# A change to a kernel

A Trainium2 kernel in raw Bass. Each change is traced through the code before it is run; then its result is given, and at the end why.

## The inputs

The reference program's inputs, by name, type and shape:

~~~text
L0_attn_x: float32 [2, 2048, 256]
L0_attn_w_attn: float32 [256, 768]
L0_attn_w_proj: float32 [256, 256]
L0_attn_lambda_q1: float32 [8]
L0_attn_lambda_q2: float32 [8]
L0_attn_lambda_k1: float32 [8]
L0_attn_lambda_k2: float32 [8]
L0_attn_gamma: float32 [16]
L0_ffn_gate_w: float32 [8, 256]
L0_ffn_beta: float32 [8]
L0_ffn_gate_proj_w: float32 [8, 256, 512]
L0_ffn_up_proj_w: float32 [8, 256, 512]
L0_ffn_down_proj_w: float32 [8, 512, 256]
L0_ffn_shared_gate_w: float32 [1, 256, 512]
L0_ffn_shared_up_w: float32 [1, 256, 512]
L0_ffn_shared_down_w: float32 [1, 512, 256]
L1_attn_in_proj_w: float32 [1024, 256]
L1_attn_conv_w: float32 [512, 1, 4]
L1_attn_conv_b: float32 [512]
L1_attn_x_proj_w: float32 [48, 512]
L1_attn_dt_proj_w: float32 [512, 16]
L1_attn_dt_proj_b: float32 [512]
L1_attn_A_log: float32 [512, 16]
L1_attn_D_skip: float32 [512]
L1_attn_out_proj_w: float32 [256, 512]
L1_ffn_k0: bool [512, 1024]
L1_ffn_k1: bool [1024, 1024]
L1_ffn_k2: bool [1024, 256]
L1_ffn_s0: float32 []
L1_ffn_s1: float32 []
L1_ffn_s2: float32 []
~~~

## The kernel

This version passes the check below. Parts that the changes do not touch are left out, as marked.

~~~python
import numpy as np
import concourse.bass as bass
from concourse import mybir
from contextlib import ExitStack
F32 = mybir.dt.float32
BF16 = mybir.dt.bfloat16
F16 = mybir.dt.float16
U32 = mybir.dt.uint32
U8 = mybir.dt.uint8
ACT = mybir.ActivationFunctionType
ALU = mybir.AluOpType
AX = mybir.AxisListType
P = 128
BATCH, T, D = 2, 2048, 256
N = BATCH * T
BLK = 512
NBLK = N // BLK
BPB = T // BLK
# ... lines 19 to 26 left out
CREDIT = 1
# ... lines 28 to 34 left out
CT = DI // P
NS = 16
NTAP = 4
# ... lines 38 to 49 left out
    def __init__(self, eng, sem, per_turn=0):
        self.eng, self.sem, self.per, self.n, self.base = eng, sem, per_turn, 0, 0
# ... lines 52 to 63 left out
def phase_norm_qkv(nc, io, keep, dram):
    with ExitStack() as ctx:
        sb = lambda name, shape, dt=F32: ctx.enter_context(nc.sbuf_tensor(name, shape, dt))
        ps = lambda name, shape, dt=F32: ctx.enter_context(nc.psum_tensor(name, shape, dt))
        sems = []
        sem = lambda name: credited(ctx, nc, sems, name)
# ... lines 70 to 79 left out
        before = sb("before", [P, P])
# ... lines 81 to 136 left out
        consts = sem("a_consts")
# ... lines 138 to 155 left out
        def _(sp):
# ... lines 157 to 163 left out
            def stores(b, q):
                blk = b * BPB + q
# ... lines 166 to 172 left out
            with sp.Fori(0, BATCH) as b:
                with sp.Fori(0, BPB) as q:
                    blk = b * BPB + q
# ... lines 176 to 191 left out
        def _(pool):
# ... lines 193 to 205 left out
            pool.affine_select(out=before[:], in_=before[:], compare_op=ALU.is_gt, fill=0.0, base=0,
                               pattern=[[1, P]], channel_multiplier=-1).then_inc(consts, 1)
# ... lines 208 to 217 left out
        def _(dve):
# ... lines 219 to 223 left out
            with dve.Fori(0, NBLK) as blk:
# ... lines 225 to 233 left out
                dve.tensor_scalar(rstd[:], mv[:, :, 1], EPS, None, ALU.add).then_inc(stats_ready, 1)
# ... lines 235 to 246 left out
                c.after(dve.tensor_tensor(sel[:], psL[:], beta[:].unsqueeze(1).to_broadcast([P, TPB, E]), ALU.add))
# ... lines 248 to 263 left out
                c.after(dve.tensor_tensor(both[:], hot[:, 0], hot[:, 1], ALU.add))
                for j in range(TPB):
                    ins = dve.tensor_tensor(seen[:, j + 1], seen[:, j], both[:, j], ALU.add)
# ... lines 267 to 280 left out
                c.after(dve.tensor_tensor(place[:], psK[:], region[:].unsqueeze(1).to_broadcast([P, TPB, E]), ALU.add))
# ... lines 282 to 287 left out
                c.after(dve.tensor_reduce(picked[:].rearrange("p w k j -> p (w k j)"),
                                          pick[:].rearrange("p w k j e -> p (w k j) e"), AX.X, ALU.add))
# ... lines 290 to 303 left out
            c.mark(dve.tensor_tensor(tail_f[:], count[:], region[:], ALU.add))
# ... lines 305 to 308 left out
            c.after(dve.tensor_reduce(tiles[:], wide[:, :, 0:NT], AX.X, ALU.add))
# ... lines 310 to 313 left out
            c.after(dve.tensor_reduce(ends[:], wide2[:, :, 0:E], AX.X, ALU.add))
            c.after(dve.tensor_tensor(starts[:], ends[:], tiles[:], ALU.subtract))
            c.after(dve.scalar_tensor_tensor(out=shift[:], in0=starts[:], scalar=-float(P), in1=region[:],
                                             op0=ALU.mult, op1=ALU.add))
# ... lines 318 to 323 left out
            c.after(dve.tensor_reduce(table_f[:, 0, NT:TT], wide2[:].rearrange("p e t -> p t e"), AX.X, ALU.add))
            c.after(dve.scalar_tensor_tensor(out=wide2[:], in0=routed, scalar=float(P),
                                             in1=shift[:].unsqueeze(2).to_broadcast([P, E, RT]),
                                             op0=ALU.mult, op1=ALU.add))
            c.after(dve.tensor_tensor(wide2[:], wide[:], wide2[:], ALU.mult))
            c.mark(dve.tensor_reduce(table_f[:, 1, NT:TT], wide2[:].rearrange("p e t -> p t e"), AX.X, ALU.add))
            c.mark(dve.memset(table_f[:, 0, 0:NT], float(E)))
            c.mark(dve.tensor_scalar(table_f[:, 1, 0:NT], iota_m, float(E * REG), None, ALU.add))
# ... lines 332 to 336 left out
            c.after(dve.tensor_reduce(yshift[:], pickall, AX.X, ALU.add))
            c.after(dve.tensor_tensor(yslot_f[:], keep["slot"][:].rearrange("p b k -> p (b k)"), yshift[:],
                                      ALU.subtract))
            c.after(dve.tensor_scalar(keep["yslot"][:].rearrange("p b k -> p (b k)"), yslot_f[:], float(N), None,
                                      ALU.add))
        @block.scalar
        def _(act):
# ... lines 344 to 351 left out
            act.copy(gateT[:].rearrange("p k e -> p (k e)"), psL[:, 0:KD, :].rearrange("p k e -> p (k e)"))\
               .then_inc(gateT_ready, 1)
            with act.Fori(0, BATCH) as b:
                with act.Fori(0, BPB) as q:
                    blk = b * BPB + q
# ... lines 357 to 361 left out
                    for k in range(KD):
                        ins = act.copy(xnT[:, k], psT[:, k])
# ... lines 364 to 374 left out
                    act.copy(keep["v"][:, b, :, bass.ds(q * TPB, TPB), :].rearrange("p h j d -> p j h d"),
                             psV[:].rearrange("p j (h d) -> p j h d", h=HEADS)).then_inc(v_free, 1)
        @block.tensor
        def _(pe):
            pe.wait_ge(w_in, 48 + CREDIT)
            pe.wait_ge(consts, 1 + CREDIT)
# ... lines 381 to 423 left out
def phase_experts(nc, io, keep, dram):
    with ExitStack() as ctx:
        sb = lambda name, shape, dt=F32: ctx.enter_context(nc.sbuf_tensor(name, shape, dt))
        ps = lambda name, shape, dt=F32: ctx.enter_context(nc.psum_tensor(name, shape, dt))
        sems = []
        sem = lambda name: credited(ctx, nc, sems, name)
# ... lines 430 to 444 left out
        gu_done, sg_ready, h_ready = sem("m_gu_done"), sem("m_sg_ready"), sem("m_h_ready")
# ... lines 446 to 486 left out
        def _(act):
            def step(i, s):
                if known(i, 0):
                    act.wait_ge(gu_done, i + 1 + CREDIT)
                    if known(i, 2):
                        act.wait_ge(h_ready, i - 1 + CREDIT)
                    act.activation(sg[:, s], psG[:, s], ACT.Silu).then_inc(sg_ready, 1)
                if known(i - 1, 0):
# ... lines 495 to 497 left out
                    act.copy(hT[:, 1 - s].rearrange("p m t -> p (m t)"), psH[:, 1 - s].rearrange("p m t -> p (m t)"))\
# ... lines 499 to 501 left out
        def _(dve):
            def step(i, s):
# ... lines 504 to 508 left out
                if known(i, 0):
# ... lines 510 to 512 left out
                    dve.tensor_tensor(h[:, s], sg[:, s], psU[:, s], ALU.mult).then_inc(h_ready, 1)
# ... lines 514 to 520 left out
        def _(pe):
# ... lines 522 to 529 left out
            def step(i, s):
                if known(i, 0):
                    e = pe.value_load(at(keep["table"][0:1, 0], i), min_val=0, max_val=E)
                    pe.wait_ge(xT_ready, i + 1 + CREDIT)
                    if known(i, 2):
                        pe.wait_ge(h_ready, i - 1 + CREDIT)
# ... lines 536 to 551 left out
                if known(i - 1, 0):
                    pe.wait_ge(h_ready, i + CREDIT)
# ... lines 554 to 559 left out
def score_steps():
    out = []
    for c in range(BPB):
# ... lines 563 to 570 left out
def phase_attention(nc, io, keep, dram):
    with ExitStack() as ctx:
        sb = lambda name, shape, dt=F32: ctx.enter_context(nc.sbuf_tensor(name, shape, dt))
        ps = lambda name, shape, dt=F32: ctx.enter_context(nc.psum_tensor(name, shape, dt))
        sems = []
        sem = lambda name: credited(ctx, nc, sems, name)
        STEPS, ITEMS = score_steps(), max_items()
# ... lines 578 to 582 left out
        LAG = 4
# ... lines 584 to 588 left out
        LAST = [max(k for k, s in enumerate(STEPS) if s[0] == c) for c in range(BPB)]
# ... lines 590 to 597 left out
        pmax = sb("pmax", [P, 2, ST_T, BPB])
# ... lines 599 to 648 left out
        def place_items():
# ... lines 650 to 652 left out
            for x, cost in enumerate(costs):
                at = (done + cost / 2) / sum(costs) - AHEAD
                done += cost
                k, where = 0, (at if at >= 0 else at + 1) * sum(spans)
                while sum(spans[:k + 1]) < where:
# ... lines 658 to 663 left out
        START = [("max", 0, x) for x in range(NITEM)] + [("turn", 0, 0)]
        START += [("max", 1, x) for k in range(NSTEP) for x in EARLY[k]]
        def fills_at(g):
# ... lines 667 to 674 left out
            for m in (n - 1, n):
                for c in range(BPB):
# ... lines 677 to 679 left out
        FILLS = [fills_at(g) for g in range(END)]
        PLACE = {fill: at for at, fill in enumerate(START + [x for fills in FILLS for x in fills])}
        def freed(eng, fill):
            at = PLACE[fill]
# ... lines 684 to 687 left out
        def sums_at(g, lag):
            return [(m, c) for m in (g // NSTEP - 1, g // NSTEP) for c in range(BPB)
# ... lines 690 to 726 left out
        def _(pool):
# ... lines 728 to 779 left out
            for g in range(END):
# ... lines 781 to 787 left out
                for m, c in sums_at(g, POST):
                    if c == BPB - 1:
                        combine(m)
        @block.scalar
        def _(act):
# ... lines 793 to 800 left out
            def copy_sum(n, c):
                act.wait_ge(pv_done, NSTEP * n + LAST[c] + 1 + CREDIT)
                act.copy(ov[c % 2][:], psV[:]).then_inc(ov_ready, 1)
            def copy_fold(n, c):
                at = PLACE[("fold", n, c)]
# ... lines 806 to 808 left out
                act.copy(o[:, n % 2, TPB * c:TPB * c + TPB].rearrange("p i a d -> p (i a d)"),
                         psR[at % BANKS][:, 0:TPB * 2 * OC]).then_inc(ring_free[at % BANKS], 1)
            def copy_max(n):
                at = PLACE[("turn", n, 0)]
                act.wait_ge(ring_full, at + 1 + CREDIT)
                act.wait_ge(mpart_ready, n + CREDIT)
                act.copy(mT[:], psR[at % BANKS][0:2 * ST_T, 0:P]).then_inc(ring_free[at % BANKS], 1)
# ... lines 816 to 827 left out
        def _(dve):
# ... lines 829 to 832 left out
            lc.after(dve.tensor_reduce(lam_s[:], lam_w[:], AX.X, ALU.add))
            dve.wait_ge(lam_exp, 1 + CREDIT)
            lc.after(dve.tensor_tensor(lam[:, 0:1], lam_e[:, 0:1], lam_e[:, 1:2], ALU.subtract))
            dve.tensor_scalar(lam[:, 1:2], lam[:, 0:1], LAMBDA_INIT, None, ALU.add).then_inc(lam_ready, 1)
# ... lines 837 to 844 left out
            def take_max(n, x):
                a, i, ch, w = ITEMS[x]
                at = PLACE[("max", n, x)]
# ... lines 848 to 858 left out
            def weights(n):
                freed(dve, ("fold", n, BPB - 1))
# ... lines 861 to 871 left out
            for g in range(END):
                fills(FILLS[g])
                for n, c in sums_at(g, POST):
                    if c == BPB - 1:
                        weights(n)
        @block.tensor
        def _(pe):
            pe.wait_ge(masks, 7 + CREDIT)
            def take(fill):
                at = PLACE[fill]
# ... lines 882 to 899 left out
            def fold_sum(n, c):
                pe.wait_ge(ov_ready, BPB * n + c + 1 + CREDIT)
# ... lines 902 to 927 left out
            def value_products(g):
# ... lines 929 to 933 left out
                if st == 0:
                    pe.wait_ge(v_ready, n + 1 + CREDIT)
                    pe.wait_ge(ov_ready, BPB * n + c + CREDIT)
# ... lines 937 to 950 left out
def phase_project(nc, io, keep, dram):
    with ExitStack() as ctx:
        sb = lambda name, shape, dt=F32: ctx.enter_context(nc.sbuf_tensor(name, shape, dt))
        ps = lambda name, shape, dt=F32: ctx.enter_context(nc.psum_tensor(name, shape, dt))
        sems = []
        sem = lambda name: credited(ctx, nc, sems, name)
# ... lines 957 to 1028 left out
        def _(pool):
            pool.memset(pcarry[:], 0.0).then_inc(pool_set, 1)
            pool.wait_ge(pool_set, 1 + CREDIT)
            with pool.Fori(0, NBLK) as blk:
# ... lines 1033 to 1042 left out
                pool.tensor_tensor(xf[:], x[:], f[:], ALU.add).then_inc(xf_ready, 1)
        @block.scalar
        def _(act):
# ... lines 1046 to 1048 left out
            def copy_heads(n):
                act.wait_ge(yT_done, n + 1 + CREDIT)
                act.wait_ge(o_done, n + CREDIT)
                for k in range(KD):
                    ins = act.copy(yT[:, k], psT[:, k])
# ... lines 1054 to 1056 left out
            with act.Fori(0, NBLK) as blk:
# ... lines 1058 to 1063 left out
                for k in range(KD):
                    ins = act.copy(xnT[:, k], psN[:, k])
# ... lines 1066 to 1070 left out
        def _(dve):
# ... lines 1072 to 1080 left out
            def heads_of(n):
                m = n % NBLK
                b, q = m // BPB, m % BPB
# ... lines 1084 to 1086 left out
            def head_squares(n):
# ... lines 1088 to 1091 left out
                c.after(dve.tensor_reduce(ss[:], sq[:], AX.X, ALU.add))
                dve.tensor_scalar(var[:], ss[:], 1.0 / VD, EPS, ALU.mult, ALU.add).then_inc(var_ready, 1)
# ... lines 1094 to 1106 left out
            with dve.Fori(0, NBLK) as blk:
# ... lines 1108 to 1114 left out
                for k in range(2):
                    for j in range(TPB):
                        c.mark(dve.scalar_tensor_tensor(out=xf[:, j], in0=routed[:, k, j],
                                                        scalar=weight[:, k, j:j + 1], in1=xf[:, j],
                                                        op0=ALU.mult, op1=ALU.add))
# ... lines 1120 to 1123 left out
                dve.tensor_tensor(x1[:], psO[:], xf[:], ALU.add).then_inc(x1_ready, 1)
# ... lines 1125 to 1132 left out
                dve.tensor_scalar(vare[:], mv[:, :, 1], EPS, None, ALU.add).then_inc(vare_ready, 1)
# ... lines 1134 to 1168 left out
def phase_state_space(nc, io, keep, dram, out):
    with ExitStack() as ctx:
        sb = lambda name, shape, dt=F32: ctx.enter_context(nc.sbuf_tensor(name, shape, dt))
        ps = lambda name, shape, dt=F32: ctx.enter_context(nc.psum_tensor(name, shape, dt))
        sems = []
        sem = lambda name: credited(ctx, nc, sems, name)
# ... lines 1175 to 1177 left out
        UNITS = NS * CT
        LOADS = 25
        HALO = NTAP - 1
        PAIR = CT // 2
        SEG = NS * PAIR
        AR, HR, CR, LAG = 4, 3, 6, 2
# ... lines 1184 to 1187 left out
        conv_w = sb("conv_w", [P, CT, NTAP])
# ... lines 1189 to 1193 left out
        sgn = sb("sgn", [P, 3])
        mag = sb("mag", [P, 3])
        fac = sb("fac", [P, 4])
        w0 = sb("w0", [P, KD, F1], F16)
        w1 = sb("w1", [P, FT, F1], F16)
        w2 = sb("w2", [P, FT, D], F16)
        pick = sb("pick", [3 * 2 * NS, 2 * NS], BF16)
        xT = sb("xT_s", [P, KD, BLK])
        xh = sb("xh", [P, KD, BLK], F16)
        xl = sb("xl", [P, KD, BLK], F16)
        x1 = sb("x1_s", [P, TPB, D])
        xc = sb("xc", [P, CT, HALO + BLK])
        cv = sb("cv", [P, CT, BLK])
        sz = sb("sz", [P, 2, CT, BLK])
        xs = sb("xs", [P, 2, CT, BLK])
        xdt = sb("xdt", [RANK, BLK])
        bc = sb("bc", [3 * 2 * NS, 2, BLK], BF16)
        bc_rest = sb("bc_rest", [2 * NS, BLK])
        bc_mid = sb("bc_mid", [2 * NS, BLK], BF16)
        dt_ = sb("dt", [P, 2, CT, BLK])
        dtx = sb("dtx", [P, 2, CT, BLK])
        crep = sb("crep", [P, 2, BLK])
        a = sb("a", [P, AR, BLK])
        h = sb("h_d", [P, HR, BLK])
        hc = sb("hc", [P, CR, BLK])
        state = sb("state", [P, CT, NS])
        f1h = sb("f1h", [P, FT, BLK], F16)
        f1l = sb("f1l", [P, FT, BLK], F16)
# ... lines 1222 to 1227 stand in the diff
        w_dt = cv[:, 1, 0:CT * RANK].rearrange("p (c r) -> p c r", c=CT)
        k0 = f1l[:].rearrange("p k t -> p (k t)").bitcast(U8)[:, 0:2 * KD * F1].rearrange("p (k f) -> p k f", f=F1)
        k2 = f2l[:].rearrange("p k t -> p (k t)").bitcast(U8)[:, 0:FT * D].rearrange("p (k f) -> p k f", f=D)
        kd = f1h[:].rearrange("p (k f) t -> p k (f t)", k=4)[:, 0:KD]
        k1 = f2h[:].rearrange("p k t -> p (k t)").bitcast(U8).rearrange("p (k f) -> p k f", k=FT)
        psY = [ps(f"psYd{i}", [P, BLK]) for i in range(PAIR)]
        psU = [ps(f"psU{i}", [P, BLK]) for i in range(2)]
        psX = [ps(f"psX{i}", [P, BLK]) for i in range(2)]
        psW = [ps(f"psW{s}", [P, BLK]) for s in range(2)]
        weights = sem("d_weights")
        consts = sem("d_consts")
        wt_full = sem("d_wt_full")
        wt_free = sem("d_wt_free")
        a_exp_ready = sem("d_a_exp")
        wchain = sem("d_wchain")
        w_ready = sem("d_w_ready")
        x_in = sem("d_x_in")
        x1_in = sem("d_x1_in")
        xh_ready = sem("d_xh_ready")
        xl_ready = sem("d_xl_ready")
        full = [sem(f"d_full{s}") for s in range(2)]
# ... lines 1249 to 1254 stand in the diff
        bc_cut = sem("d_bc_cut")
        bc_ready = sem("d_bc_ready")
        xchain = sem("d_xchain")
        xs_ready = sem("d_xs_ready")
        ab_ready = sem("d_ab_ready")
        ex_ready = sem("d_ex_ready")
        ln_ready = sem("d_ln_ready")
        dt_ready = sem("d_dt_ready")
        dtx_ready = sem("d_dtx_ready")
        b_full = sem("d_b_full")
        c_full = sem("d_c_full")
        crep_ready = sem("d_crep_ready")
        u_ready = sem("d_u_ready")
        a_ready = sem("d_a_ready")
        h_ready = sem("d_h_ready")
        hc_ready = sem("d_hc_ready")
        y_added = sem("d_y_added")
        state_zero = sem("d_state_zero")
        high_ready = sem("d_high_ready")
        yg_ready = sem("d_yg_ready")
        ys_ready = sem("d_ys_ready")
        out_sent = sem("d_out_sent")
        block = ctx.enter_context(nc.Block())
        OPS = {"xz": KD, "xd": CT, "dt": 1, "l1": 2 * KD, "l2": 2 * FT, "l3": 4 * FT, "out": 2 * CT}
        INPUTS = [("xz", e) for e in range(ET)] + [("xd", 0)] + [("dt", c) for c in range(CT)]
        def pieces(blk):
            plan = [[] for _ in range(UNITS)]
            def put(kind, e, at, cuts):
                done = 0
                for n, count in enumerate(cuts):
                    plan[at + n].append((kind, e, done, done + count))
                    done += count
                assert done == OPS[kind]
            for f, at in enumerate((0, 2, 4, 6)):
                put("l1", f, at, [4])
            if blk:
                put("out", 0, 8, [2, 2, 2, 2])
            put("l1", 4, 9, [4])
            put("l1", 5, 12, [4])
            if blk:
                put("out", 1, 12, [2, 2, 2, 2])
            put("l1", 6, 14, [4])
            put("l1", 7, 17, [4])
            put("l2", 0, 18, [4, 4, 4, 4])
            for f in range(1, FT):
                put("l2", f, 18 + 4 * f, [6, 5, 5])
            put("l3", 0, 52, [6, 6, 5, 5, 5, 5])
            put("l3", 1, 58, [6, 6, 5, 5, 5, 5])
            if blk + 1 < NBLK:
# ... lines 1304 to 1312 stand in the diff
        PLAN = [pieces(blk) for blk in range(NBLK)]
        ITEMS = [(0, kind, e) for kind, e in INPUTS]
        for blk in range(NBLK):
            for t in range(UNITS):
                for kind, e, lo, hi in PLAN[blk][t]:
                    if lo == 0:
                        ahead = 1 if kind in ("xz", "xd", "dt") else -1 if kind == "out" else 0
                        ITEMS.append((blk + ahead, kind, e))
        ITEMS += [(NBLK - 1, "out", j) for j in range(2)]
        PLACE = {item: (n % 2, n // 2 + 1) for n, item in enumerate(ITEMS)}
        assert len(PLACE) == len(ITEMS)
        def weight_copies():
            got = []
            for k in range(KD):
                for half in range(2):
                    got.append((winT[:, k, half * BLK:(half + 1) * BLK], psW[len(got) % 2][:]))
            for c in range(CT):
                got.append((woutT[:, c, :], psW[len(got) % 2][:, 0:D]))
            for c in range(CT):
                got.append((wxT[:, c, :], psW[len(got) % 2][:, 0:XD]))
            got.append((wdtT[:], psW[len(got) % 2][0:RANK, :]))
            return got
        def unit(g):
# ... lines 1336 to 1341 stand in the diff
        def _(sp):
            for s in sems:
                sp.sem_inc(s, CREDIT)
            loads = [
                (w_in, io["in_proj"].rearrange("(e p) d -> p e d", p=P)),
                (w_out, io["out_proj"].rearrange("(k p) i -> p k i", p=P)),
                (w_x[0:2 * NS], io["x_proj"][RANK:XD]),
                (w_x[2 * NS:XD], io["x_proj"][0:RANK]),
                (w_dt, io["dt_proj"].rearrange("(c p) r -> p c r", p=P)),
                (conv_w[:], io["conv_w"].rearrange("(c p) o t -> p c (o t)", p=P)),
                (a_log[:], io["A_log"].rearrange("(c p) s -> p c s", p=P)),
                (k0, io["k0"].rearrange("(k p) f -> p k f", p=P)),
                (k1, io["k1"].rearrange("(k p) f -> p k f", p=P)),
                (k2, io["k2"].rearrange("(k p) f -> p k f", p=P)),
            ]
            for n, name in enumerate(("conv_b", "dt_b", "D_skip")):
                for c in range(CT):
                    loads.append((vec[:, n, c:c + 1], io[name][c * P:(c + 1) * P].unsqueeze(1)))
            for n, name in enumerate(("s0", "s1", "s2")):
                loads.append((scal[:, n:n + 1], io[name].partition_broadcast(P)))
            for dst, src in loads:
                sp.dma_start(dst, src).then_inc(weights, 16)
            assert len(loads) == LOADS
            out_blk = out.rearrange("(n j p) d -> n p j d", j=TPB, p=P)
            def load_x(nb):
                sp.dma_start(xT[:], dram["xn2T"][:, :, nb * BLK:(nb + 1) * BLK].rearrange("k p t -> p k t"))\
                  .then_inc(x_in, 16)
            def load_x1(nb):
                sp.dma_start(x1[:], dram["x1"][nb * BLK:(nb + 1) * BLK, :].rearrange("(j p) d -> p j d", p=P))\
                  .then_inc(x1_in, 16)
            def freed(nb, kind, e):
                s, n = PLACE[(nb, kind, e)]
                sp.wait_ge(free[s], n + CREDIT)
# ... lines 1375 to 1380 left out
            freed(0, "xz", ET - 1)
            sp.wait_ge(xl_ready, 2 + CREDIT)
            load_x(1)
            for blk in range(NBLK):
                if blk:
                    for j in range(2):
                        freed(blk - 1, "l3", j)
                    load_x1(blk)
                    send(blk - 1)
                if blk + 2 < NBLK:
                    sp.wait_ge(xl_ready, 2 * blk + 4 + CREDIT)
                    freed(blk + 1, "xz", ET - 1)
                    load_x(blk + 2)
            send(NBLK - 1)
            sp.wait_ge(out_sent, 16 * NBLK + CREDIT)
            sp.wait_ge(x_in, 16 * NBLK + CREDIT)
            sp.wait_ge(x1_in, 16 * NBLK + CREDIT)
        @block.gpsimd
        def _(pool):
            c = Chain(pool, consts)
            c.after(pool.memset(pick[:], 1.0))
            for part in range(3):
                rows = slice(part * 2 * NS, (part + 1) * 2 * NS)
                ins = pool.affine_select(out=pick[rows], in_=pick[rows], compare_op=ALU.is_equal, fill=0.0, base=0,
                                         pattern=[[-1, 2 * NS]], channel_multiplier=1)
                c.after(ins) if part < 2 else c.mark(ins)
            def step_size(nb, c):
                pool.wait_ge(ln_ready, nb + 1 + CREDIT)
                pool.tensor_tensor(dt_[:, nb % 2, c], dt_[:, nb % 2, c], cv[:, c], ALU.add).then_inc(dt_ready, 1)
            def gate(nb, c):
# ... lines 1411 to 1416 stand in the diff
                blk, t, c_, s = unit(g)
                pool.wait_ge(crep_ready, g // PAIR + 1 + CREDIT)
# ... lines 1419 to 1432 stand in the diff
        def _(act):
            act.wait_ge(weights, 16 * LOADS + CREDIT)
            act.activation(a_exp[:], a_log[:], ACT.Exp).then_inc(a_exp_ready, 1)
            def filled(nb, kind, e):
                s, n = PLACE[(nb, kind, e)]
                act.wait_ge(full[s], n + CREDIT)
                return s
            def copy_x(nb):
                act.wait_ge(x_in, 16 * nb + 16 + CREDIT)
                if nb:
                    filled(nb - 1, "l1", FT - 1)
                act.copy(xh[:], xT[:]).then_inc(xh_ready, 1)
            def copy_xz(nb, e):
                s = filled(nb, "xz", e)
                if e < CT:
                    if e == 0:
                        act.wait_ge(halo_ready, nb + 1 + CREDIT)
                    act.wait_ge(dt_ready, CT * nb + CREDIT)
                    act.activation(cv[:, e], psW[s][:], ACT.Copy, scale=conv_w[:, e, HALO:NTAP]).then_inc(tap_ready, 1)
# ... lines 1452 to 1461 stand in the diff
                for e in (ET - 2, ET - 1):
                    s, n = PLACE[(nb, "xz", e)]
                    act.wait_ge(free[s], n + CREDIT)
                act.activation(sz[:, nb % 2], sz[:, nb % 2], ACT.Silu).then_inc(sz_ready, 1)
            def copy_step_rows(nb):
                s = filled(nb, "xd", 0)
                act.wait_ge(bc_cut, nb + 1 + CREDIT)
                act.copy(xdt[:], psW[s][2 * NS:XD, :]).then_inc(free[s], 1)
            def split_step(nb, c):
                s = filled(nb, "dt", c)
                act.wait_ge(xs_ready, CT * nb + CT + CREDIT)
                act.activation(cv[:, c], psW[s][:], ACT.Abs, bias=vec[:, 1, c:c + 1]).then_inc(ab_ready, 1)
                act.activation(dt_[:, nb % 2, c], psW[s][:], ACT.Relu, bias=vec[:, 1, c:c + 1]).then_inc(free[s], 1)
            def log_exp(nb):
                act.wait_ge(ab_ready, CT * nb + CT + CREDIT)
                act.activation(cv[:], cv[:], ACT.Exp, scale=-1.0).then_inc(ex_ready, 1)
            def log_term(nb):
                act.wait_ge(ex_ready, nb + 1 + CREDIT)
                for c in (CT - 2, CT - 1):
                    s, n = PLACE[(nb, "dt", c)]
                    act.wait_ge(free[s], n + CREDIT)
                act.activation(cv[:], cv[:], ACT.Ln, bias=1.0).then_inc(ln_ready, 1)
            def high_part(nb, kind, f):
                s = filled(nb, kind, f)
                dst = f1h if kind == "l1" else f2h
                act.activation(dst[:, f], psW[s][:], ACT.Relu).then_inc(high_ready, 1)
            def decay(g):
                blk, t, c, s = unit(g)
                act.wait_ge(dt_ready, CT * blk + c + 1 + CREDIT)
# ... lines 1491 to 1496 stand in the diff
                    act.wait_ge(hc_ready, PAIR * (k - 1) + CREDIT)
                act.copy(crep[:, k % 2], psX[(k + 1) % 2][:]).then_inc(crep_ready, 1)
# ... lines 1499 to 1505 stand in the diff
                split_step(0, c)
            log_exp(0)
            log_term(0)
            act.wait_ge(wchain, 1 + 1 + CREDIT)
            decay(0)
            decay(1)
            spread_copy(0)
            for g in range(ALL):
# ... lines 1514 to 1519 stand in the diff
                    for kind, e, lo, hi in PLAN[blk][t - 1]:
                        if hi < OPS[kind]:
                            continue
                        if kind in ("l1", "l2"):
                            high_part(blk, kind, e)
                        if kind == "xz":
                            copy_xz(blk + 1, e)
# ... lines 1527 to 1541 stand in the diff
        @block.vector
        def _(dve):
            c = Chain(dve, wchain)
            dve.wait_ge(weights, 16 * LOADS + CREDIT)
            c.mark(dve.tensor_scalar(sgn[:], scal[:], 0.0, None, ALU.is_ge))
            dve.wait_ge(a_exp_ready, 1 + CREDIT)
            c.after(dve.tensor_scalar(a_neg[:], a_exp[:], -1.0, None, ALU.mult))
            c.after(dve.tensor_scalar(sgn[:], sgn[:], 2.0, -1.0, ALU.mult, ALU.add))
            c.after(dve.tensor_tensor(mag[:], sgn[:], scal[:], ALU.mult))
            c.mark(dve.tensor_scalar(fac[:, 0:1], mag[:, 0:1], mag[:, 1:2], 64.0, ALU.mult, ALU.mult))
            c.mark(dve.tensor_scalar(fac[:, 2:3], sgn[:, 1:2], 0.25, None, ALU.mult))
            c.after(dve.tensor_scalar(fac[:, 3:4], sgn[:, 1:2], -0.125, None, ALU.mult))
            c.mark(dve.tensor_tensor(fac[:, 1:2], fac[:, 0:1], scal[:, 2:3], ALU.mult))
            c.after(dve.tensor_tensor(kd, k0[:, 0:KD], k0[:, KD:2 * KD], ALU.subtract))
            c.mark(dve.tensor_scalar(w0[:], kd, sgn[:, 0:1], None, ALU.mult))
            c.mark(dve.tensor_scalar(w1[:], k1, fac[:, 2:3], fac[:, 3:4], ALU.mult, ALU.add))
            dve.tensor_scalar(w2[:], k2, 2.0, -1.0, ALU.mult, ALU.add).then_inc(w_ready, 1)
            for n, (dst, src) in enumerate(weight_copies()):
                dve.wait_ge(wt_full, n + 1 + CREDIT)
                dve.tensor_copy(dst, src).then_inc(wt_free, 1)
            def filled(nb, kind, e):
                s, n = PLACE[(nb, kind, e)]
                dve.wait_ge(full[s], n + CREDIT)
                return s
            def cut_x(nb, k):
                dve.wait_ge(xh_ready, nb + 1 + CREDIT)
                dve.tensor_tensor(xl[:, k], xT[:, k], xh[:, k], ALU.subtract).then_inc(xl_ready, 1)
            def convolve(nb, c, tap):
                n = CT * nb + c
                if tap == 0:
                    s, nx = PLACE[(nb, "xz", c)]
                    dve.wait_ge(tap_ready, n + 1 + CREDIT)
                    dve.wait_ge(free[s], nx + CREDIT)
                else:
                    dve.wait_ge(conv_tap, HALO * n + tap + CREDIT)
                dve.scalar_tensor_tensor(out=cv[:, c], in0=xc[:, c, tap:tap + BLK], scalar=conv_w[:, c, tap:tap + 1],
                                         in1=cv[:, c], op0=ALU.mult, op1=ALU.add).then_inc(conv_tap, 1)
            def carry_halo(nb):
                dve.wait_ge(conv_tap, HALO * CT * (nb + 1) + CREDIT)
                if (nb + 1) % BPB == 0:
                    dve.memset(xc[:, :, 0:HALO], 0.0).then_inc(halo_ready, 1)
                else:
                    dve.tensor_copy(xc[:, :, 0:HALO], xc[:, :, BLK:]).then_inc(halo_ready, 1)
            def cut_bc(nb, step):
                v, R = nb % 2, 2 * NS
                s = PLACE[(nb, "xd", 0)][0]
                if step == 0:
                    filled(nb, "xd", 0)
                    if nb >= 2:
                        dve.wait_ge(c_full, NS * 2 * (nb - 1) + CREDIT)
                        dve.wait_ge(b_full, NS * 2 * (nb - 1) + CREDIT)
                    dve.tensor_copy(bc[0:R, v], psW[s][0:R, :]).then_inc(xchain, 1)
                    dve.wait_ge(xchain, 3 * nb + 1 + CREDIT)
                    dve.tensor_tensor(bc_rest[:], psW[s][0:R, :], bc[0:R, v], ALU.subtract).then_inc(bc_cut, 1)
                if step == 1:
                    dve.wait_ge(bc_cut, nb + 1 + CREDIT)
                    dve.tensor_copy(bc_mid[:], bc_rest[:]).then_inc(xchain, 1)
                    dve.tensor_copy(bc[R:2 * R, v], bc_rest[:])
                if step == 2:
                    dve.wait_ge(xchain, 3 * nb + 2 + CREDIT)
                    dve.tensor_tensor(bc_rest[:], bc_rest[:], bc_mid[:], ALU.subtract).then_inc(xchain, 1)
                if step == 3:
                    dve.wait_ge(xchain, 3 * nb + 3 + CREDIT)
                    dve.tensor_copy(bc[2 * R:3 * R, v], bc_rest[:]).then_inc(bc_ready, 1)
            def scaled_input(nb, c):
                dve.wait_ge(dt_ready, CT * nb + c + 1 + CREDIT)
                dve.wait_ge(xs_ready, CT * nb + c + 1 + CREDIT)
                dve.tensor_tensor(dtx[:, nb % 2, c], dt_[:, nb % 2, c], xs[:, nb % 2, c], ALU.mult).then_inc(dtx_ready, 1)
            def input_term(g):
                blk, t, c, s = unit(g)
                if g % PAIR == 0:
                    dve.wait_ge(b_full, g // PAIR + 1 + CREDIT)
                dve.wait_ge(dtx_ready, CT * blk + c + 1 + CREDIT)
                if g >= 2:
                    dve.wait_ge(h_ready, g - 1 + CREDIT)
                dve.tensor_tensor(psU[g % 2][:], dtx[:, blk % 2, c], psX[g // PAIR % 2][:], ALU.mult).then_inc(u_ready, 1)
            def scan(g):
                blk, t, c, s = unit(g)
# ... lines 1620 to 1625 stand in the diff
                                       ALU.mult, ALU.add).then_inc(h_ready, 1)
            def add_skip(nb, c):
                dve.wait_ge(y_added, UNITS * nb + SEG * (c // PAIR + 1) + CREDIT)
                dve.scalar_tensor_tensor(out=xs[:, nb % 2, c], in0=xs[:, nb % 2, c], scalar=vec[:, 2, c:c + 1],
                                         in1=psY[c % PAIR][:], op0=ALU.mult, op1=ALU.add).then_inc(yg_ready, 1)
            def low_part(nb, kind, f):
                s = PLACE[(nb, kind, f)][0]
                dve.wait_ge(high_ready, 2 * FT * nb + (f if kind == "l1" else FT + f) + 1 + CREDIT)
                hi, lo = (f1h, f1l) if kind == "l1" else (f2h, f2l)
                dve.scalar_tensor_tensor(out=lo[:, f], in0=psW[s][:], scalar=0.0, in1=hi[:, f],
                                         op0=ALU.max, op1=ALU.subtract).then_inc(free[s], 1)
            def sign_out(nb, f):
                if f == 0:
                    dve.wait_ge(x1_in, 16 * nb + 16 + CREDIT)
                    dve.wait_ge(out_sent, 16 * nb + CREDIT)
                s = filled(nb, "l3", f)
                dve.scalar_tensor_tensor(out=r[:, 2 * f:2 * f + 2].rearrange("p j d -> p (j d)"),
                                         in0=psW[s][:], scalar=fac[:, 1:2],
                                         in1=x1[:, 2 * f:2 * f + 2].rearrange("p j d -> p (j d)"),
                                         op0=ALU.mult, op1=ALU.add).then_inc(free[s], 1)
            def add_out(nb, j):
                s = filled(nb, "out", j)
                sl, nl = PLACE[(nb, "l3", j)]
                dve.wait_ge(free[sl], nl + CREDIT)
                dve.tensor_tensor(r[:, 2 * j:2 * j + 2].rearrange("p j d -> p (j d)"), psW[s][:],
                                  r[:, 2 * j:2 * j + 2].rearrange("p j d -> p (j d)"), ALU.add).then_inc(free[s], 1)
            dve.memset(xc[:, :, 0:HALO], 0.0).then_inc(halo_ready, 1)
            dve.wait_ge(wt_free, len(weight_copies()) + CREDIT)
            for c in range(CT):
                for tap in range(HALO):
                    convolve(0, c, tap)
            carry_halo(0)
            for k in range(KD):
                cut_x(0, k)
            for step in range(4):
                cut_bc(0, step)
            for c in range(CT):
                scaled_input(0, c)
            input_term(0)
            for g in range(ALL):
                blk, t, c, s = unit(g)
                if g + 1 < ALL:
                    input_term(g + 1)
                scan(g)
                if t == 0 and blk:
                    sign_out(blk - 1, 1)
                if t == 1 and blk:
                    for i in range(PAIR):
                        add_skip(blk - 1, PAIR + i)
                if t == 33:
                    for i in range(PAIR):
                        add_skip(blk, i)
                if t:
                    for kind, e, lo, hi in PLAN[blk][t - 1]:
                        if hi < OPS[kind]:
                            continue
                        if kind in ("l1", "l2"):
                            low_part(blk, kind, e)
                        if kind == "l3":
                            sign_out(blk, e)
# ... lines 1686 to 1701 stand in the diff
            for j in range(2):
                add_out(NBLK - 1, j)
        @block.tensor
        def _(pe):
            pe.wait_ge(weights, 16 * LOADS + CREDIT)
            pe.wait_ge(consts, 4 + CREDIT)
            ident = keep["ident"]
            n = [0]
            def bank():
                if n[0] >= 2:
                    pe.wait_ge(wt_free, n[0] - 1 + CREDIT)
                n[0] += 1
                return psW[(n[0] - 1) % 2]
            for k in range(KD):
                for half in range(2):
                    dst = bank()
                    for e in range(4):
                        ins = pe.transpose(dst[:, e * P:(e + 1) * P], w_in[:, half * 4 + e, k * P:(k + 1) * P], ident[:])
                    ins.then_inc(wt_full, 1)
            for c in range(CT):
                dst = bank()
                for k in range(KD):
                    ins = pe.transpose(dst[:, k * P:(k + 1) * P], w_out[:, k, c * P:(c + 1) * P], ident[:])
                ins.then_inc(wt_full, 1)
            for c in range(CT):
                pe.transpose(bank()[:, 0:XD], w_x[:, c * P:(c + 1) * P], ident[0:XD, 0:XD]).then_inc(wt_full, 1)
            dst = bank()
            for c in range(CT):
# ... lines 1730 to 1733 left out
            def place(nb, kind, e, first):
                s, n = PLACE[(nb, kind, e)]
                if first and n > 1:
                    pe.wait_ge(free[s], n - 1 + CREDIT)
                return s, psW[s]
            def freed(nb, kind, e):
                s, n = PLACE[(nb, kind, e)]
                pe.wait_ge(free[s], n + CREDIT)
            def input_products(nb, kind, e, lo, hi):
                s, dst = place(nb, kind, e, lo == 0)
                v = nb % 2
                if kind == "xz":
# ... lines 1746 to 1749 left out
                elif kind == "xd":
                    for c in range(lo, hi):
                        pe.wait_ge(xs_ready, CT * nb + c + 1 + CREDIT)
                        ins = pe.matmul(dst[0:XD, :], wxT[:, c], xs[:, v, c], start=(c == 0), stop=(c == CT - 1))
                else:
                    if e == 0:
                        freed(nb, "xd", 0)
# ... lines 1757 to 1803 left out
            def spread_c(k):
                if k:
                    pe.wait_ge(u_ready, PAIR * k + CREDIT)
                pe.matmul(psX[(k + 1) % 2][:], pick[:, NS + k % NS:NS + k % NS + 1].to_broadcast([3 * 2 * NS, P]),
                          bc[:, k // (NS * 2) % 2], start=True, stop=True).then_inc(c_full, 1)
            def add_state(g):
                blk, t, c, s = unit(g)
                if s == 0 and g >= SEG:
                    pe.wait_ge(yg_ready, g // SEG * PAIR - PAIR + c % PAIR + 1 + CREDIT)
                pe.wait_ge(hc_ready, g + 1 + CREDIT)
                pe.matmul(psY[c % PAIR][:], ident[:], hc[:, g % CR], start=(s == 0), stop=(s == NS - 1),
# ... lines 1815 to 1819 left out
            for g in range(ALL):
                blk, t, c, s = unit(g)
                k = g // PAIR + 1
                if g % PAIR == 0 and k < SPREADS:
                    spread_b(k)
                for kind, e, lo, hi in PLAN[blk][t]:
                    if kind in ("xz", "xd", "dt"):
# ... lines 1827 to 1831 left out
                if g % PAIR == 0 and k < SPREADS:
# ... lines 1833 to 1850 left out
        sb = lambda c, name, shape, dt=F32: c.enter_context(nc.sbuf_tensor(name, shape, dt))
# ... lines 1852 to 1872 left out
_SHORT = {
# ... lines 1874 to 1877 left out
    "L0_ffn_shared_down_w": "shared_down", "L1_attn_in_proj_w": "in_proj", "L1_attn_conv_w": "conv_w",
# ... lines 1879 to 1900 left out
~~~

## The check

Each version is built for the chip and then run in the instruction-level simulator with its race detector on. The run must end, and the outputs must be finite and agree with the reference within bounds. A version can fail by a data race, a semaphore race, a deadlock, NaN or inf, wrong values, a read of memory that it has not written, or a refusal by the build. The simulator fills memory that was never written with NaN and refuses most reads of bytes that still belong to an earlier tile.

## Change 1, to the kernel above

~~~diff
--- before.py
+++ after.py
@@ -1222,6 +1222,7 @@
         f2h = sb("f2h", [P, FT, BLK], F16)
         f2l = sb("f2l", [P, FT, BLK], F16)
         r = sb("r", [P, TPB, D])
+        shifted = sb("shifted", [P, BLK])
         w_in = dtx[:, 0].rearrange("p c (h t) -> p (c h) t", h=2)
         w_out = dt_[:, 0, 0:KD]
         w_x = cv[0:XD, 0]
@@ -1249,6 +1250,8 @@
         free = [sem(f"d_free{s}") for s in range(2)]
         tap_ready = sem("d_tap_ready")
         conv_tap = sem("d_conv_tap")
+        shift_ready = sem("d_shift_ready")
+        state_ready = sem("d_state_ready")
         halo_ready = sem("d_halo_ready")
         sz_copied = sem("d_sz_copied")
         sz_ready = sem("d_sz_ready")
@@ -1304,9 +1307,9 @@
                 for e in range(CT):
                     put("xz", e, 1 + 2 * e, [2])
                 put("xz", CT, 25, [2])
-                put("xd", 0, 28, [2, 2])
+                put("xd", 0, 30, [2, 2])
                 for c in range(CT):
-                    put("dt", c, 33 + 4 * c, [1])
+                    put("dt", c, 35 + 4 * c, [1])
                 for e in range(CT + 1, ET):
                     put("xz", e, 48 + e - CT, [2])
             return plan
@@ -1336,6 +1339,9 @@
             blk, t = g // UNITS, g % UNITS
             pair, step = t // SEG, t % SEG
             return blk, t, pair * PAIR + step % PAIR, step // PAIR
+        def kept(g):
+            blk, t = g // UNITS, g % UNITS
+            return UNITS * sum(b % BPB < BPB - 1 for b in range(blk)) + t + 1
         ALL = NBLK * UNITS
         SPREADS = ALL // PAIR
         @block.sync
@@ -1411,6 +1417,24 @@
                 pool.wait_ge(yg_ready, CT * nb + c + 1 + CREDIT)
                 pool.wait_ge(sz_ready, nb + 1 + CREDIT)
                 pool.tensor_tensor(sz[:, nb % 2, c], xs[:, nb % 2, c], sz[:, nb % 2, c], ALU.mult).then_inc(ys_ready, 1)
+            def convolve(nb, c, tap):
+                n = CT * nb + c
+                if tap == 0:
+                    s, nx = PLACE[(nb, "xz", c)]
+                    pool.wait_ge(tap_ready, n + 1 + CREDIT)
+                    pool.wait_ge(free[s], nx + CREDIT)
+                pool.wait_ge(conv_tap, HALO * n + tap + CREDIT)
+                pool.tensor_scalar(shifted[:], xc[:, c, tap:tap + BLK], conv_w[:, c, tap:tap + 1], None, ALU.mult)\
+                    .then_inc(shift_ready, 1)
+                pool.wait_ge(shift_ready, HALO * n + tap + 1 + CREDIT)
+                pool.tensor_tensor(cv[:, c], shifted[:], cv[:, c], ALU.add).then_inc(conv_tap, 1)
+            def scaled_input(nb, c):
+                pool.wait_ge(dt_ready, CT * nb + c + 1 + CREDIT)
+                pool.wait_ge(xs_ready, CT * nb + c + 1 + CREDIT)
+                if nb >= 2:
+                    pool.wait_ge(u_ready, UNITS * (nb - 1) + CREDIT)
+                pool.tensor_tensor(dtx[:, nb % 2, c], dt_[:, nb % 2, c], xs[:, nb % 2, c], ALU.mult).then_inc(dtx_ready, 1)
+            pool.wait_ge(consts, 4 + CREDIT)
             for c_ in range(CT):
                 step_size(0, c_)
             for g in range(ALL):
@@ -1419,14 +1443,18 @@
                 pool.wait_ge(h_ready, g + 1 + CREDIT)
                 if g >= CR:
                     pool.wait_ge(y_added, g - CR + 1 + CREDIT)
-                pool.tensor_tensor(hc[:, g % CR], h[:, g % HR], crep[:, g // PAIR % 2], ALU.mult)
-                pool.tensor_copy(state[:, c_, s:s + 1], h[:, g % HR, BLK - 1:BLK]).then_inc(hc_ready, 1)
+                pool.tensor_tensor(hc[:, g % CR], h[:, g % HR], crep[:, g // PAIR % 2], ALU.mult).then_inc(hc_ready, 1)
                 if blk and t in (3, 5):
                     gate(blk - 1, PAIR + (t - 3) // 2)
                 if t in (35, 37):
                     gate(blk, (t - 35) // 2)
-                if blk + 1 < NBLK and t in (50, 53, 56, 59):
-                    step_size(blk + 1, (t - 50) // 3)
+                if blk + 1 < NBLK:
+                    if 3 <= t < 3 + 2 * HALO * CT and t % 2:
+                        convolve(blk + 1, (t - 3) // 2 // HALO, (t - 3) // 2 % HALO)
+                    if t in (53, 55, 57, 59):
+                        step_size(blk + 1, (t - 53) // 2)
+                    if t in (54, 56, 58, 60):
+                        scaled_input(blk + 1, (t - 54) // 2)
             for i in range(PAIR):
                 gate(NBLK - 1, PAIR + i)
         @block.scalar
@@ -1452,10 +1480,10 @@
                     act.copy(xc[:, e, HALO:], psW[s][:]).then_inc(free[s], 1)
                 else:
                     act.copy(sz[:, nb % 2, e - CT], psW[s][:]).then_inc(free[s], 1)
-            def silu_conv(nb):
+            def silu_conv(nb, channels):
                 if nb >= 2:
                     act.wait_ge(ys_ready, CT * (nb - 1) + CREDIT)
-                for c in range(CT):
+                for c in channels:
                     act.wait_ge(conv_tap, HALO * (CT * nb + c + 1) + CREDIT)
                     act.activation(xs[:, nb % 2, c], cv[:, c], ACT.Silu, bias=vec[:, 0, c:c + 1]).then_inc(xs_ready, 1)
             def silu_gate(nb):
@@ -1491,6 +1519,11 @@
                 if g >= AR:
                     act.wait_ge(h_ready, g - AR + 1 + CREDIT)
                 act.activation(a[:, g % AR], dt_[:, blk % 2, c], ACT.Exp, scale=a_neg[:, c, s:s + 1]).then_inc(a_ready, 1)
+            def keep_state(g):
+                blk, t, c, s = unit(g)
+                if blk % BPB < BPB - 1:
+                    act.wait_ge(h_ready, g + 1 + CREDIT)
+                    act.copy(state[:, c, s:s + 1], h[:, g % HR, BLK - 1:BLK]).then_inc(state_ready, 1)
             def spread_copy(k):
                 act.wait_ge(c_full, k + 1 + CREDIT)
                 if k >= 2:
@@ -1499,7 +1532,7 @@
             for e in range(ET):
                 copy_xz(0, e)
             copy_x(0)
-            silu_conv(0)
+            silu_conv(0, range(CT))
             silu_gate(0)
             copy_step_rows(0)
             for c in range(CT):
@@ -1514,6 +1547,8 @@
                 blk, t, c, s = unit(g)
                 if g + 2 < ALL:
                     decay(g + 2)
+                if g:
+                    keep_state(g - 1)
                 if g % PAIR == PAIR - 1 and g // PAIR + 1 < SPREADS:
                     spread_copy(g // PAIR + 1)
                 if t:
@@ -1527,15 +1562,15 @@
                         if kind == "dt":
                             split_step(blk + 1, e)
                 if blk + 1 < NBLK:
-                    if t == 16:
-                        silu_conv(blk + 1)
+                    if t == 28:
+                        silu_conv(blk + 1, range(CT))
                     if t == 19:
                         copy_x(blk + 1)
-                    if t == 31:
+                    if t == 33:
                         copy_step_rows(blk + 1)
-                    if t == 47:
+                    if t == 49:
                         log_exp(blk + 1)
-                    if t == 48:
+                    if t == 50:
                         log_term(blk + 1)
                     if t == 54:
                         silu_gate(blk + 1)
@@ -1620,6 +1655,8 @@
                 dve.wait_ge(a_ready, g + 1 + CREDIT)
                 if g >= HR:
                     dve.wait_ge(hc_ready, g - HR + 1 + CREDIT)
+                    if unit(g - HR)[0] % BPB < BPB - 1:
+                        dve.wait_ge(state_ready, kept(g - HR) + CREDIT)
                 dve.wait_ge(u_ready, g + 1 + CREDIT)
                 dve.tensor_tensor_scan(h[:, g % HR], a[:, g % AR], psU[g % 2][:],
                                        0.0 if blk % BPB == 0 else state[:, c, s:s + 1],
@@ -1686,16 +1723,12 @@
                         if kind == "out":
                             add_out(blk - 1, e)
                 if blk + 1 < NBLK:
-                    if 3 <= t < 3 + HALO * CT:
-                        convolve(blk + 1, (t - 3) // HALO, (t - 3) % HALO)
-                    if t == 15:
+                    if t == 28:
                         carry_halo(blk + 1)
                     if t in (20, 21):
                         cut_x(blk + 1, t - 20)
-                    if 30 <= t < 34:
-                        cut_bc(blk + 1, t - 30)
-                    if t in (52, 55, 58, 61):
-                        scaled_input(blk + 1, (t - 52) // 3)
+                    if 32 <= t < 36:
+                        cut_bc(blk + 1, t - 32)
             sign_out(NBLK - 1, 1)
             for i in range(PAIR):
                 add_skip(NBLK - 1, PAIR + i)
~~~

### Trace

1. Hunks in order.
 - `shifted` [P, BLK] F32: 2048 B per partition. New semaphores `shift_ready` and `state_ready`.
 - `pieces`: `xd` moves from unit 28 to 30, and `dt` from 33+4c to 35+4c. This changes `ITEMS`, `PLACE` and the psW banks.
 - `kept(g)` counts state copies.
 - Pool: gains `convolve` and `scaled_input`, waits on `consts`, loses the state copy. `hc_ready` now sits on the `hc` product.
 - Act: gains `keep_state`. `silu_conv` moves to t=28, `copy_step_rows` to 33, `log_exp` to 49, `log_term` to 50.
 - DVE: `scan` gains a `state_ready` wait. It loses the loop convolve and `scaled_input`; `carry_halo` moves to 28 and `cut_bc` to 32..35.

2. Space, in bytes. The views give KD=2, CT=4, FT=8, F1=1024, and UNITS=64.
 - w0, w1, w2: 24576. xT, xh, xl, x1: 12288. xc: 8240. cv: 8192. sz, xs: 32768. xdt, bc, bc_rest, bc_mid: 7168.
 - dt_, dtx: 32768. crep: 4096. a, h, hc: 26624. state: 256. Four f buffers: 32768. r: 4096. conv_w, pick, sgn, mag, fac: 168.
 - These come to 194008, or 196056 with `shifted`.
 - The allocations for winT, woutT, wxT, wdtT, vec, scal and the A tiles are unprinted. Their uses suggest about 15.9 KB with RANK 16, giving near 211990; `ident` adds about 512, near 212500.
 - The Trainium skill's SBUF page gives about 208 KiB (212992 B). The fit is thin, and what else `keep` holds is left out. No printed line shows an overflow, so this remains a risk.

3. State copy. Does `scan(g)` see its state? Block 0, g=0: Act writes it in iteration 1 through `keep_state(0)`, after `h_ready` 1. `scan(64)` waits `state_ready` for `kept(61)`=62, which covers copy 0. For g=192 (block 3), g-3=189 lies in block 2 and `kept`=190. From g=195 the wait is skipped because block 3 is not kept, but `scan(194)` already waited `kept(191)`=192 on the same queue. Block 4 starts from 0.0, and `kept(256)`=193 follows on. The read is ordered.

4. Reuse of h: `scan(g)` overwrites the slot of g-3, which was read by Pool (`hc_ready` g-2) and, in kept blocks, by Act (`state_ready`). Both are waited for. Could this cycle? `keep_state(g-3)` runs in Act iteration g-2, directly after `decay(g)`, which `scan(g)` needs anyway, and it needs only `scan(g-3)`. No cycle forms.

5. `hc_ready` users: `add_state` needs hc and `spread_copy` needs crep released. Both are properties of the multiply that now carries the increment.

6. Pool `convolve`: t=3,5,...,25 gives 12 calls, (c,tap) from (0,0) to (3,2). For nb=1, n=4, the first wait is `conv_tap` 12, DVE's prologue total. `shifted` is written after the previous `conv_tap` and read after `shift_ready` HALO*n+tap+1. But `shift_ready` starts counting only with nb=1, since block 0's taps run on DVE.

7. Following that count: the first Pool call has n = CT*1+0 = 4 and tap 0. It issues `tensor_scalar(...).then_inc(shift_ready, 1)`, bringing `shift_ready` to CREDIT+1. It then executes `pool.wait_ge(shift_ready, HALO * n + tap + 1 + CREDIT)` = 13+CREDIT. Is there another incrementer for the missing 12? The DVE `convolve` increments only `conv_tap`. The SP loop `for s in sems: sp.sem_inc(s, CREDIT)` adds CREDIT=1. The diff adds no further increment. The left-out lines of this phase are in SP's send and freed region and in PE's products; the semaphore is new and the diff is its whole set of uses, so unchanged lines cannot name it.

8. Could Pool's convolve run with nb=0? The loop calls `convolve(blk + 1, ...)` from blk=0, so nb is at least 1. Of the per-block functions, the prologue on Pool calls only `step_size(0, c_)`. The value reached is 2 and the wait wants 14.

9. Consequence: Pool stops in block 0 at t=3, g=3. `hc_ready` stays at 4 increments (g=0..3). `scan(7)` waits `hc_ready` for g-HR+1=5 and never passes. DVE stops, then Act in `decay` for want of `h_ready`, and PE in `add_state`. Nothing else can release Pool.

10. Remaining places.
 - `conv_w` and xc on Pool are covered by `tap_ready`, `halo_ready` and `free[s]`.
 - `xd` now follows l2 f=3 in `ITEMS` and takes the bank of l2 f=2, freed at DVE t=29. `dt` 0 at 35 takes the `xd` bank, freed by `copy_step_rows` at t=33. `xz` 5 at 49 takes the l2 f=7 bank, freed at DVE t=49, whose prerequisites are PE units up to 48. That is only a stall.
 - `scaled_input` waits `u_ready` UNITS*(nb-1), which covers the old dtx readers.
 - `dtx_ready` moves from DVE to Pool after four increments, and Pool's `h_ready` wait orders the hand-over.
 - `consts` reaches 4 by Pool's own chain.

11. Weighing: the `shift_ready` wait asks for 13 increments when one has been made, on every schedule, in the first convolution on Pool. That strands Pool and then all engines. A space refusal at build would come earlier, but no printed line establishes it. The forecast is a deadlock.

Verdict before the run: it deadlocks (chance of passing: 3 in 100).

### Result

The version deadlocked.

~~~text
DeadlockException: Deadlock detected!
simulate(): machine quiescent with 43 timeline(s) still parked — deadlock:
  core 0 I-30257: parked on SemWait { wait: SyncWait { sync_type: semaphore, id: 210, ant_name: Some("d_xl_ready"), wait_mode: sem_ge_imm, wait_value: Some(5), wait_reg: None }, receive_overhead_ns: 0 }
  core 0 I-30357: parked on SemWait { wait: SyncWait { sync_type: semaphore, id: 217, ant_name: Some("d_shift_ready"), wait_mode: sem_ge_imm, wait_value: Some(14), wait_reg: None }, receive_overhead_ns: 35 }
  core 0 I-33173: parked on SemWait { wait: SyncWait { sync_type: semaphore, id: 237, ant_name: Some("d_hc_ready"), wait_mode: sem_ge_imm, wait_value: Some(7), wait_reg: None }, receive_overhead_ns: 8 }
  core 0 I-37052: parked on SemWait { wait: SyncWait { sync_type: semaphore, id: 237, ant_name: Some("d_hc_ready"), wait_mode: sem_ge_imm, wait_value: Some(6), wait_reg: None }, receive_overhead_ns: 11 }
  core 0 I-41899: parked on SemWait { wait: SyncWait { sync_type: semaphore, id: 237, ant_name: Some("d_hc_ready"), wait_mode: sem_ge_imm, wait_value: Some(6), wait_reg: None }, receive_overhead_ns: 29 }
[cut]
~~~

## Trying a fix

Step 7 found this fault: `d_shift_ready` is parked at 14, its 13 plus `CREDIT`, with one increment made. The count must start at `nb` = 1, so subtract `CT` from `n` in that wait only; `conv_tap` really has the prologue's 12.

~~~diff
--- before.py
+++ after.py
@@ -1427,5 +1427,5 @@
                 pool.tensor_scalar(shifted[:], xc[:, c, tap:tap + BLK], conv_w[:, c, tap:tap + 1], None, ALU.mult)\
                     .then_inc(shift_ready, 1)
-                pool.wait_ge(shift_ready, HALO * n + tap + 1 + CREDIT)
+                pool.wait_ge(shift_ready, HALO * (n - CT) + tap + 1 + CREDIT)
                 pool.tensor_tensor(cv[:, c], shifted[:], cv[:, c], ALU.add).then_inc(conv_tap, 1)
             def scaled_input(nb, c):
~~~

The first Pool call now waits for 1 + `CREDIT`, and each later call for one more, exactly as many as the multiplies issued. No allocation changes, and the version already built. The risk is what the early deadlock hid: the moved `xd` and `dt` banks, the `state_ready` counts and the `dtx` hand-over. Recounted with `PAIR` = 2, the printed waits close without a cycle; left-out products remain the main doubt. Chance of passing: 87 in 100.

The patched version passed the check.

The passing run confirms that the smaller target ends the deadlock, and no race or wrong value shows behind it; the patched version was not run on a chip. The patch cures the fault: Pool still waits for its own multiply before it reads `shifted`. It gives up no overlap and no part of the change. No other printed wait needs mending. The moved units and the state copy passed together with it, so none is proven alone.

## Why change 1 failed

The deciding rule comes from the code: a wait on a semaphore that only the waiting engine increments must not exceed the credit plus the increments it issued before the wait. Before the change the taps of every block ran on DVE and counted in `conv_tap` from block 0, so an index absolute over blocks was right. A chip would hang too (not run): the missing increments are in no queue.

The trace in hindsight. The forecast of a deadlock was right. Steps 6 to 8 decided it, and their counts hold. Step 7 lists the left-out lines of the phase too narrowly, since set-up lines near its start (1175 to 1193 in part) are left out too; none of them can name the new semaphore, so the count stands.

Step 9 is false in one clause: "then Act in `decay` for want of `h_ready`". `scan(6)` completes, since it needs only four `hc_ready` increments, so `decay(9)` and `keep_state(6)` pass. Act parks earlier, in `spread_copy(4)` at loop trip 7, where it waits for `PAIR * (k - 1) + CREDIT` = 7.

Step 2's unprinted allocations were a guess; the build completing settles that space doubt. The deadlocked run did not reach the later state and `dtx` orderings of steps 3 and 10, and reached the slot reuse of step 4 only up to `scan(6)`. The patched version keeps those lines and passes.

To carry over. When a loop body moves to another engine but its first block stays behind, recount every new semaphore from the first call that increments it. An index that is absolute over blocks suits only a semaphore whose count includes block 0.
